# A change to a kernel

A Trainium2 kernel in raw Bass for eight cores. Each change is traced through the code before it is run; then its result is given, and at the end why.

## The inputs

From the reference program:

~~~python
kernel_name = 'mk_seq_preln_d1_jaxref_1024_203db6'
def setup_inputs(seed: int = 0):
    np.random.seed(seed)
    _w = jnp.asarray
    def _L0_attn_setup():
        import jax, jax.numpy as jnp
        import numpy as np
        from math import sqrt
        DIM = 1024
        RANK = 64
        B, T = (4, 4096)
        def _xavier(key, shape):
            fan_in, fan_out = (shape[1], shape[0])
            limit = sqrt(6.0 / (fan_in + fan_out))
            return jax.random.uniform(key, shape, jnp.float32, -limit, limit)
        key = jax.random.key(seed)
        kx, kq, kk, kv = jax.random.split(key, 4)
        return {'x': jax.random.normal(kx, (B, T, DIM), jnp.float32), 'Q': _xavier(kq, (RANK, DIM)), 'K': _xavier(kk, (RANK, DIM)), 'VO': _xavier(kv, (DIM, DIM))}
    _L0_attn_in = _L0_attn_setup()
    def _L0_ffn_setup():
        import jax, jax.numpy as jnp
        import numpy as np
        EPS = 1e-08
        key = jax.random.key(seed)
        kx, kw = jax.random.split(key)
        x = jax.random.normal(kx, (8, 4096, 1024), dtype=jnp.float32)
        weight = jax.random.normal(kw, (1024, 1024), dtype=jnp.float32) * (1.0 / np.sqrt(1024))
        return {'x': x, 'weight': weight}
    _L0_ffn_in = _L0_ffn_setup()
    _d = {
        "L0_attn_x": _L0_attn_in["x"],
        "L0_attn_Q": _L0_attn_in["Q"],
        "L0_attn_K": _L0_attn_in["K"],
        "L0_attn_VO": _L0_attn_in["VO"],
        "L0_ffn_weight": _L0_ffn_in["weight"],
    }
    _x0 = _d["L0_attn_x"]
    _d["L0_attn_x"] = jax.random.normal(jax.random.fold_in(jax.random.key(seed), 1), (4, 4096, 1024), dtype=_x0.dtype)
    del _x0
    return _d
~~~

## The kernel

This version passes the check below. Parts that the changes do not touch are left out, as marked.

~~~python
import numpy as np
import concourse.bass as bass
import concourse.mybir as mybir
from concourse.bass_utils import run_bass_kernel_spmd
from contextlib import ExitStack
F32 = mybir.dt.float32
BF16 = mybir.dt.bfloat16
AX = mybir.AxisListType.X
AF = mybir.ActivationFunctionType
OP = mybir.AluOpType
D = 1024
R = 64
DC = 8
NT = 32
NQ = 16
NG = 8
NB = 4
MAGIC = 12582912.0
S1_EARLY = [(t, j) for j in range(NG) for t in range(4)]
S1_LEAD = [(t, j) for t in range(4, 8) for j in range(NG)]
S1_LATE = [(t, j) for t in range(8, NQ) for j in range(NG)]
S1_ALL = S1_EARLY + S1_LEAD + S1_LATE
S1_BANK = [(2, 3, 6, 7)[s % 4] for s in range(len(S1_EARLY))]
S1_BANK += [4 + s % 4 for s in range(len(S1_LEAD))] + [5 + s % 3 for s in range(len(S1_LATE))]
S1_END = {}
for s, (t, j) in enumerate(S1_ALL):
    S1_END[t // 4] = s + 1
S1_LAG = 6
def s1_bank_free(s):
    return max([u + 1 for u in range(s) if S1_BANK[u] == S1_BANK[s]], default=0)
S1_STEPS = [[] for _ in range(NT + 1)]
for s, (t, j) in enumerate(S1_EARLY):
    S1_STEPS[min(4 * j + 5 + t, NT)].append(s)
def kq_evicted(g):
    return 0 if g < 0 else g + 1 + min(g + 1, NB)
def share(n_items, first, last, slot):
    if not first <= slot <= last:
        return range(0)
    k, n = slot - first, last - first + 1
    return range(n_items * k // n, n_items * (k + 1) // n)
def st_share(n, slot):
    return share(NT, 16, 31, slot) if n == 0 else share(NT, 2, 31, slot)
VO_SLOT = {(t // 4 + 1) * 32 + 8 * (t % 4) + 1: t for t in range(NQ - 4)}
RS_SLOT = {k + 3: t for k, t in VO_SLOT.items()}
AT_SLOT = {k + 7: t for k, t in VO_SLOT.items()}
FF_SLOT = {k + 11: t for k, t in VO_SLOT.items()}
LAST = 32 * NB
WABS_SLOT = {8 + j // 2: (j - 1, j) for j in range(1, DC, 2)}
WTOT_SLOT = 12
WQ_SLOT = {16 + 2 * j: j for j in range(DC)}
TL = NQ - 4
TAIL = [("T", 11), ("V", 12), ("F", 11), ("V", 13), ("V", 14), ("V", 15), ("T", 12), ("F", 12), ("T", 13), ("F", 13),
        ("T", 14), ("F", 14), ("T", 15), ("F", 15)]
PAIRS = [(k, "V", t, 4) for k, t in VO_SLOT.items()] + [(k, "F", t, 4) for k, t in FF_SLOT.items() if k < LAST]
PAIRS = [x[1:] for x in sorted(PAIRS)]
PAIRS += [("V", 12, 2), ("F", 11, 4), ("V", 13, 0), ("V", 14, 4), ("V", 15, 0), ("F", 12, 2), ("F", 13, 4),
          ("F", 14, 2), ("F", 15, 0)]
PAIR_OF = {(kind, t): b for kind, t, b in PAIRS}
def pair_before(kind, t):
    at = [x[:2] for x in PAIRS].index((kind, t))
    same = [x[:2] for x in PAIRS[:at] if x[2] == PAIRS[at][2]]
    return same[-1] if same else None
def build_nc():
    nc = bass.Bass("TRN2", target_bir_lowering=False, dynamic_dma_scratch_size=4096)
    xb = nc.dram_tensor("xb", [128 * NT, D], F32, kind="ExternalInput").ap()
    kq = nc.dram_tensor("kq", [128, DC * 128], F32, kind="ExternalInput").ap()
    vo = nc.dram_tensor("vo", [D, D], F32, kind="ExternalInput").ap()
    wt = nc.dram_tensor("wt", [D, D], F32, kind="ExternalInput").ap()
    y = nc.dram_tensor("y", [128 * NQ, D], F32, kind="ExternalOutput").ap()
    es = ExitStack()
    with es:
        def sb(name, shape, dt=F32):
            return es.enter_context(nc.sbuf_tensor(name, shape, dt))
        def sem(name):
            return es.enter_context(nc.semaphore(name))
        xn = sb("xn", [128, NT * 1024], BF16)
        PT = [sb("PT0", [128, NT * 512], BF16), sb("PT1", [128, NT * 512], BF16)]
        VOc = sb("VOc", [128, DC * 1024], BF16)
        wq = sb("wq", [128, DC * 1024], BF16)
        xkT = sb("xkT", [66, NT * 128], BF16)
        xqT = sb("xqT", [66, NQ * 128], BF16)
        OT = [sb(f"OT{p}", [128, DC * 512], BF16) for p in range(2)]
        hx = [sb(f"hx{p}", [128, D]) for p in range(2)]
        hn = sb("hn", [128, D])
        aq = [sb(f"aq{p}", [128, D], BF16) for p in range(2)]
        aqT = sb("aqT", [128, D], BF16)
        KQT = sb("KQT", [128, DC * 128], BF16)
        ident = sb("ident", [128, 128], BF16)
        ones32 = sb("ones32", [128, 32], BF16)
        onesf = sb("onesf", [128, 128])
# ... lines 91 to 96 left out
        nmr = sb("nmr", [128, NT])
        pmax = sb("pmax", [128, NQ * NG])
        nm = sb("nm", [128, NQ])
        HL = sb("HL", [128, 2 * NQ], BF16)
        ssum = sb("ssum", [128, 512])
        rinv = sb("rinv", [128, NQ])
        asum8 = sb("asum8", [128, 8])
# ... lines 104 to 106 left out
        PT1f = PT[1][:].bitcast(F32)
        xs = [PT1f[:, 1024 * p:1024 * (p + 1)] for p in range(8)]
        xnT = [PT[0][:, 8192 + 4096 * p:8192 + 4096 * (p + 1)] for p in range(2)]
        PT0f = PT[0][:].bitcast(F32)
        hxt = [PT0f[:, 1024 * r:1024 * (r + 1)] for r in range(4)]
        hnt = [PT0f[:, 1024 * r:1024 * (r + 1)] for r in range(4, 8)]
        aTt = [OT[0][:, 1024 * r:1024 * (r + 1)] for r in range(4)]
        def hx_of(t):
            return hx[t % 2][:] if t < TL else hxt[t - TL]
        def aT_of(t):
            return aqT[:] if t < TL else aTt[t - TL]
        pb = [es.enter_context(nc.psum_tensor(f"pb{k}", [128, 512], F32)) for k in range(8)]
# ... lines 119 to 122 left out
        d_r = [sem(f"d_r{p}") for p in range(2)]
        d_o = [sem(f"d_o{p}") for p in range(2)]
        d_t = [sem(f"d_t{r}") for r in range(4)]
        a_hn, v_sc, g_round, a_aq = sem("a_hn"), sem("v_sc"), sem("g_round"), sem("a_aq")
        g_init, g_scaled, g_clip, g_xn = sem("g_init"), sem("g_scaled"), sem("g_clip"), sem("g_xn")
        v_seq = sem("v_seq")
        v_mv, v_nmr, v_s1 = sem("v_mv"), sem("v_nmr"), sem("v_s1")
        a_ln, a_rstd, a_xn, a_xT, a_kq = sem("a_ln"), sem("a_rstd"), sem("a_xn"), sem("a_xT"), sem("a_kq")
        t_xT, t_kq, t_s1 = sem("t_xT"), sem("t_kq"), sem("t_s1")
        v_HL, t_rows, v_rows = sem("v_HL"), sem("t_rows"), sem("v_rows")
        t_st, a_exp, t_pv, a_ot = sem("t_st"), sem("a_exp"), sem("t_pv"), sem("a_ot")
        t_sum, v_ss, t_sr, v_rinv = sem("t_sum"), sem("v_ss"), sem("t_sr"), sem("v_rinv")
        a_wabs, v_wsum, t_wtot, v_ws, a_wq = (sem("a_wabs"), sem("v_wsum"), sem("t_wtot"), sem("v_ws"),
                                              sem("a_wq"))
# ... lines 137 to 148 left out
            def load(t):
                if t >= 2:
                    e.wait_ge(d_o[t % 2], 16 * (t // 2))
                e.dma_start(out=hx[t % 2][:], in_=xb[128 * t:128 * (t + 1), :]).then_inc(d_r[t % 2], 16)
# ... lines 153 to 167 left out
        def _(e):
# ... lines 169 to 181 left out
            for i in range(1, NT, 2):
                e.wait_ge(d_x[i % 8], 16 * (i // 8 + 1))
                e.wait_ge(a_rstd, i // 2 + 1)
                e.tensor_scalar(out=xn[:, 1024 * i:1024 * (i + 1)], in0=xs[i % 8], scalar1=mv[:, 2 * i:2 * i + 1],
                                scalar2=rstd[:, i:i + 1], op0=OP.subtract, op1=OP.mult).then_inc(g_xn, 1)
            e.dma_start(out=VOc[:].rearrange("p (c f) -> p c f", f=1024),
                        in_=vo.rearrange("(c p) f -> p c f", p=128)).then_inc(d_vo, 16)
            e.wait_ge(v_ws, 1)
            for j in range(DC):
                e.tensor_scalar(out=xs[j], in0=xs[j], scalar1=wst[:, 2:3], scalar2=MAGIC,
                                op0=OP.mult, op1=OP.add).then_inc(g_scaled, 1)
                e.wait_ge(g_scaled, j + 1)
                e.tensor_scalar(out=xs[j], in0=xs[j], scalar1=MAGIC + 1.0, scalar2=MAGIC - 1.0,
# ... lines 195 to 201 left out
        def _(e):
            done = [0]
            def own(inst):
                done[0] += 1
                inst.then_inc(v_seq, 1)
            def settle():
                e.wait_ge(v_seq, done[0])
            def half_stats(i, eh):
                p = 12 * (i % 2) + 6 * eh
                own(e.bn_stats(out=st6[:, p:p + 6], in_=xs[i % 8][:, 512 * eh:512 * eh + 512]))
                return done[0]
            def aggregate(i, after):
                p = 12 * (i % 2)
                e.wait_ge(v_seq, after)
                e.bn_aggr(out=mv[:, 2 * i:2 * i + 2], in_=st6[:, p:p + 12]).then_inc(v_mv, 1)
            def shift(k):
                c = slice(2 * k, 2 * k + 2)
                e.wait_ge(a_rstd, k + 1)
                e.scalar_tensor_tensor(out=nmr[:, c], in0=mv[:, 4 * k:4 * k + 4].rearrange("p (t two) -> p t two", two=2)[:, :, 0],
                                       scalar=-1.0, in1=rstd[:, c], op0=OP.mult, op1=OP.mult).then_inc(v_nmr, 1)
            def s1_max(s):
                t, j = S1_ALL[s]
                e.wait_ge(t_s1, s + 1)
                e.reduce_max(out=pmax[:, NG * t + j:NG * t + j + 1], in_=pb[S1_BANK[s]][:], axis=AX).then_inc(v_s1, 1)
            def negmax(n):
                e.wait_ge(v_s1, S1_END[n])
                own(e.tensor_reduce(out=nm[:, 4 * n:4 * n + 4],
                                    in_=pmax[:, 4 * NG * n:4 * NG * (n + 1)].rearrange("p (t j) -> p t j", j=NG),
                                    axis=AX, op=OP.max, negate=True))
                hl = HL[:, 8 * n:8 * n + 8].rearrange("p (t two) -> p t two", two=2)
                settle()
                own(e.tensor_copy(out=hl[:, :, 0], in_=nm[:, 4 * n:4 * n + 4]))
                settle()
                e.tensor_tensor(out=hl[:, :, 1], in0=nm[:, 4 * n:4 * n + 4], in1=hl[:, :, 0],
                                op=OP.subtract).then_inc(v_HL, 1)
            def rows(n):
                e.wait_ge(t_rows, n + 1)
                e.tensor_copy(out=xqT[64:66, 512 * n:512 * n + 512], in_=pb[7][64:66, :]).then_inc(v_rows, 1)
            both = 0
            for i in range(NT):
                e.wait_ge(d_x[i % 8], 16 * (i // 8 + 1))
# ... lines 243 to 250 left out
                if i >= S1_LAG:
                    for s in S1_STEPS[i - S1_LAG]:
                        s1_max(s)
            aggregate(NT - 1, both)
            shift(NT // 2 - 1)
            for now in S1_STEPS[NT - S1_LAG:]:
                for s in now:
                    s1_max(s)
            negmax(0)
            rows(0)
            def weight_scale():
                e.wait_ge(a_wabs, DC)
                e.reduce_sum(out=wst[:, 0:1], in_=asum8[:], axis=AX).then_inc(v_wsum, 1)
                e.wait_ge(t_wtot, 1)
                own(e.tensor_scalar(out=wst[:, 1:2], in0=pb[4][:, 0:1], scalar1=1.0 / (D * D), scalar2=1e-8,
                                    op0=OP.mult, op1=OP.add))
                settle()
                own(e.reciprocal(out=wst[:, 2:3], in_=wst[:, 1:2]))
                e.tensor_scalar_mul(out=wst[:, 3:4], in0=wst[:, 1:2], scalar1=1.0 / 127.0).then_inc(v_ws, 1)
                settle()
            def row_sums(n):
                e.wait_ge(t_sum, n + 1)
                e.tensor_copy(out=ssum[:], in_=pb[7][:]).then_inc(v_ss, 1)
            def row_inv(n):
                e.wait_ge(t_sr, n + 1)
                e.reciprocal(out=rinv[:, 4 * n:4 * n + 4], in_=pb[7][:, 0:4]).then_inc(v_rinv, 1)
            def chain(t):
                p = t % 2
# ... lines 279 to 346 left out
            def out_rows(t):
                h = hx_of(t)
                b = PAIR_OF["F", t]
                e.wait_ge(t_f, t + 1)
                for eh in range(2):
                    c = slice(512 * eh, 512 * eh + 512)
                    e.scalar_tensor_tensor(out=h[:, c], in0=pb[b + eh][:], scalar=tst[:, 8 * t + 7:8 * t + 8],
                                           in1=h[:, c], op0=OP.mult, op1=OP.add).then_inc(v_out, 1)
            for kb in range(NT):
                s1_max(S1_END[0] + kb)
            negmax(1)
            rows(1)
            for n in range(NB):
                for slot in range(8 if n == 0 else 0, 32):
                    k = 32 * n + slot
                    if n == 0:
                        for s in share(2 * NT, 10, 28, slot):
                            s1_max(S1_END[1] + s)
                        if slot == 29:
                            negmax(2)
                            negmax(3)
                        if slot == 31:
                            row_sums(0)
                    if k == WTOT_SLOT:
                        weight_scale()
                    if n >= 1 and slot == 0:
                        row_inv(n - 1)
                    if 1 <= n < 3 and slot == 1:
                        rows(n + 1)
                    if n >= 1 and slot == 4:
                        row_sums(n)
                    if k in VO_SLOT:
# ... lines 379 to 398 left out
        def _(e):
            def rstd_of(k):
                c = slice(2 * k, 2 * k + 2)
                e.wait_ge(v_mv, 2 * k + 2)
                e.activation(out=lnv[:, c], in_=mv[:, 4 * k:4 * k + 4].rearrange("p (t two) -> p t two", two=2)[:, :, 1],
                             func=AF.Ln, bias=eps[:, 0:1]).then_inc(a_ln, 1)
                e.wait_ge(a_ln, k + 1)
                e.activation(out=rstd[:, c], in_=lnv[:, c], func=AF.Exp, scale=-0.5).then_inc(a_rstd, 1)
            def normalise(i):
                e.wait_ge(v_nmr, i // 2 + 1)
                e.activation(out=xn[:, 1024 * i:1024 * (i + 1)], in_=xs[i % 8], func=AF.Identity,
                             bias=nmr[:, i:i + 1], scale=rstd[:, i:i + 1]).then_inc(a_xn, 1)
            def evict_xT(i):
                g, r = divmod(i, 4)
                e.wait_ge(t_xT, i + 1)
                if g >= 2:
                    e.wait_ge(t_kq, g - 1)
                e.copy(out=xnT[g % 2].rearrange("p (c f) -> p c f", f=512)[:, :, 128 * r:128 * r + 128],
                       in_=pbh[4 + i % 2].rearrange("p (c f) -> p c f", f=128)).then_inc(a_xT, 1)
            def evict_kq(g):
                e.wait_ge(t_kq, g + 1)
                e.copy(out=xkT[0:64, 512 * g:512 * g + 512], in_=pb[g % 2][0:64, :]).then_inc(a_kq, 1)
                if g < NB:
                    e.mul(out=xqT[0:64, 512 * g:512 * g + 512], in_=pb[g % 2][64:128, :],
                          mul=1.0 / 32.0).then_inc(a_kq, 1)
            e.wait_ge(g_init, 8)
            rstd_of(0)
            for i in range(NT):
                if i % 2 == 0 and i + 2 < NT:
# ... lines 428 to 431 left out
                    evict_xT(i - 1)
                if i >= 5 and i % 4 == 1:
                    evict_kq(i // 4 - 1)
            evict_xT(NT - 1)
            evict_kq(NG - 1)
            def exps(n, kb):
                e.wait_ge(t_st, NT * n + kb + 1)
                if n == 1 and kb % 4 == 0:
                    e.wait_ge(a_wq, kb // 4 + 1)
                if n >= 2 and kb == 0:
                    e.wait_ge(t_pv, DC * (n - 1))
                    e.wait_ge(t_sum, n - 1)
                e.activation(out=PT[n % 2][:, 512 * kb:512 * kb + 512], in_=pb[2 + kb % 2][:],
                             func=AF.Exp).then_inc(a_exp, 1)
            def evict_ot(n, c):
                e.wait_ge(t_pv, DC * n + c + 1)
                if n >= 2 and c == 0:
                    e.wait_ge(t_vo, 4 * (n - 1))
                e.copy(out=OT[n % 2][:, 512 * c:512 * c + 512], in_=pb[c % 2][:]).then_inc(a_ot, 1)
            def weight_abs(j):
                e.wait_ge(d_w[j], 16)
                if j:
                    e.wait_ge(a_wabs, j)
                e.activation(out=hn[:], in_=xs[j], func=AF.Abs, accum_out=asum8[:, j:j + 1]).then_inc(a_wabs, 1)
            def weight_quant(j):
                e.wait_ge(g_clip, j + 1)
                e.activation(out=wq[:, 1024 * j:1024 * (j + 1)], in_=xs[j], func=AF.Copy, bias=-MAGIC).then_inc(a_wq, 1)
            def rstd2(t):
                s = tst[:, 8 * t:8 * t + 8]
                e.wait_ge(v_mv2, t + 1)
                e.activation(out=s[:, 3:4], in_=s[:, 1:2], func=AF.Ln, bias=eps[:, 0:1]).then_inc(a_ln2, 1)
                e.wait_ge(a_ln2, t + 1)
                e.activation(out=s[:, 3:4], in_=s[:, 3:4], func=AF.Exp, scale=-0.5).then_inc(a_rstd2, 1)
            def evict_aT(t):
                e.wait_ge(t_aT, t + 1)
                if t < TL:
                    if t:
                        e.wait_ge(t_f, t)
                else:
                    e.wait_ge(t_vo, TL)
                e.copy(out=aT_of(t), in_=pbh[6]).then_inc(a_aT, 1)
            def rounded(t):
                e.wait_ge(g_round, t - TL + 1)
                e.wait_ge(t_aT, t - 1)
                e.activation(out=aq[t % 2][:], in_=hnt[t - TL], func=AF.Copy, bias=-MAGIC).then_inc(a_aq, 1)
            def centre(t):
                e.wait_ge(v_mv2, t + 1)
                e.activation(out=hnt[t - TL], in_=hxt[t - TL], func=AF.Identity, bias=tst[:, 8 * t:8 * t + 1],
                             scale=-1.0).then_inc(a_hn, 1)
            for kb in range(NT):
                exps(0, kb)
            evict_ot(0, 0)
            evict_ot(0, 1)
            for n in range(NB):
                for slot in range(8 if n == 0 else 0, 32):
                    k = 32 * n + slot
                    if slot % 4 == 3:
                        evict_ot(n, slot // 4)
                    if k in WQ_SLOT:
                        weight_quant(WQ_SLOT[k])
# ... lines 492 to 519 left out
        def _(e):
            def xpose(i):
                e.wait_ge((a_xn, g_xn)[i % 2], i // 2 + 1)
                if i >= 2:
                    e.wait_ge(a_xT, i - 1)
                for j in range(DC):
                    last = e.transpose(pbh[4 + i % 2][:, 128 * j:128 * j + 128],
                                       xn[:, 1024 * i + 128 * j:1024 * i + 128 * j + 128], ident[:])
                last.then_inc(t_xT, 1)
            def project(g):
                e.wait_ge(a_xT, 4 * g + 4)
                if g >= 2:
                    e.wait_ge(a_kq, kq_evicted(g - 2))
                for c in range(DC):
                    last = e.matmul(pb[g % 2][:], KQT[:, 128 * c:128 * c + 128], xnT[g % 2][:, 512 * c:512 * c + 512],
                                    start=(c == 0), stop=(c == DC - 1))
                last.then_inc(t_kq, 1)
            def s1(s):
                t, j = S1_ALL[s]
                e.wait_ge(a_kq, kq_evicted(max(t // 4, j)))
                if s1_bank_free(s):
                    e.wait_ge(v_s1, s1_bank_free(s))
                e.matmul(pb[S1_BANK[s]][:], xqT[0:66, 128 * t:128 * t + 128], xkT[0:66, 512 * j:512 * j + 512],
                         start=True, stop=True).then_inc(t_s1, 1)
            def rows(n):
                e.wait_ge(v_HL, n + 1)
                if n >= 2:
                    e.wait_ge(v_rinv, n - 1)
                for r in range(4):
                    t = 4 * n + r
                    last = e.matmul(pb[7][64:66, 128 * r:128 * r + 128], HL[:, 2 * t:2 * t + 2], ident[:],
                                    start=True, stop=True)
                last.then_inc(t_rows, 1)
            def st(n, kb):
                e.wait_ge(v_rows, n + 1)
                if NT * n + kb >= 2:
                    e.wait_ge(a_exp, NT * n + kb - 1)
                else:
                    e.wait_ge(v_s1, max(u + 1 for u in range(len(S1_EARLY)) if S1_BANK[u] == 2 + kb))
                e.matmul(pb[2 + kb % 2][:], xkT[0:66, 128 * kb:128 * kb + 128], xqT[0:66, 512 * n:512 * n + 512],
                         start=True, stop=True).then_inc(t_st, 1)
            def pv(n, c, kb):
                if kb == 0 and DC * n + c >= 2:
                    e.wait_ge(a_ot, DC * n + c - 1)
                if c < 1:
                    e.wait_ge(a_exp, NT * n + kb + 1)
                last = e.matmul(pb[c % 2][:], xn[:, 1024 * kb + 128 * c:1024 * kb + 128 * c + 128],
                                PT[n % 2][:, 512 * kb:512 * kb + 512], start=(kb == 0), stop=(kb == NT - 1))
                if kb == NT - 1:
                    last.then_inc(t_pv, 1)
            def sums(n):
                if n == 0:
                    e.wait_ge(v_s1, len(S1_ALL))
                elif n < 3:
                    e.wait_ge(v_rows, n + 2)
                else:
                    e.wait_ge(v_rinv, n)
                for r in range(8):
                    for q in range(4):
                        last = e.matmul(pb[7][32 * q:32 * q + 32, :], ones32[:],
                                        PT[n % 2][:, 512 * (4 * r + q):512 * (4 * r + q) + 512],
                                        start=(r == 0), stop=(r == 7))
                last.then_inc(t_sum, 1)
            def sum_rows(n):
                e.wait_ge(v_ss, n + 1)
                for r in range(4):
                    last = e.matmul(pb[7][:, r:r + 1], ssum[:, 128 * r:128 * r + 128], sel[:], start=True, stop=True)
                last.then_inc(t_sr, 1)
            def pair_free(kind, t):
                prev = pair_before(kind, t)
                if prev is None:
                    e.wait_ge(v_ws, 1)
                elif prev[0] == "V":
                    e.wait_ge(v_hop, 2 * prev[1] + 2)
                else:
                    e.wait_ge(v_out, 2 * prev[1] + 2)
            def proj_out(t):
# ... lines 597 to 599 left out
                if t == 0:
                    e.wait_ge(d_vo, 16)
                for c in range(DC):
                    e.wait_ge(a_ot, DC * n + c + 1)
                    for eh in range(2):
                        last = e.matmul(pb[b + eh][:], OT[n % 2][:, 512 * c + 128 * r:512 * c + 128 * r + 128],
                                        VOc[:, 1024 * c + 512 * eh:1024 * c + 512 * eh + 512],
                                        start=(c == 0), stop=(c == DC - 1))
                last.then_inc(t_vo, 1)
            def apose(t):
                if t < TL:
                    e.wait_ge(v_aq, t + 1)
                else:
                    e.wait_ge(a_aq, t - TL + 1)
                if t:
                    e.wait_ge(a_aT, t)
                for j in range(DC):
                    last = e.transpose(pbh[6][:, 128 * j:128 * j + 128], aq[t % 2][:, 128 * j:128 * j + 128], ident[:])
                last.then_inc(t_aT, 1)
            def ffn(t):
                b = PAIR_OF["F", t]
                e.wait_ge(a_aT, t + 1)
                if t == 0:
                    e.wait_ge(a_wq, DC)
                pair_free("F", t)
                for j in range(DC):
                    for oh in range(2):
                        last = e.matmul(pb[b + oh][:], aT_of(t)[:, 128 * j:128 * j + 128],
                                        wq[:, 1024 * j + 512 * oh:1024 * j + 512 * oh + 512],
                                        start=(j == 0), stop=(j == DC - 1))
                last.then_inc(t_f, 1)
# ... lines 631 to 635 left out
                    project(i // 4 - 1)
                for s in S1_STEPS[i]:
                    s1(s)
            project(NG - 1)
            for s in S1_STEPS[NT]:
                s1(s)
            rows(0)
            st(0, 0)
            st(0, 1)
            for kb in range(NT):
                pv(0, 0, kb)
                pv(0, 1, kb)
                if kb + 2 < NT:
                    st(0, kb + 2)
                s1(S1_END[0] + kb)
            for n in range(NB):
                for slot in range(8 if n == 0 else 0, 32):
                    k = 32 * n + slot
                    now = share(2 * NT, 10, 28, slot) if n == 0 else range(0)
                    for kb in range(8):
                        pv(n, slot // 4, 8 * (slot % 4) + kb)
                        if kb % 2 == 1 and kb // 2 < len(now):
                            s1(S1_END[1] + now[kb // 2])
                    if n == 0:
                        if slot == 9:
                            rows(1)
                            e.wait_ge(v_rows, 2)
                        if slot == 31:
                            sums(0)
                    if k == WTOT_SLOT:
                        e.wait_ge(v_wsum, 1)
                        e.matmul(pb[4][:, 0:1], onesf[:], wst[:, 0:1], start=True, stop=True).then_inc(t_wtot, 1)
                    if n >= 1 and slot == 0:
                        sum_rows(n - 1)
                    if 1 <= n < 3 and slot == 1:
                        rows(n + 1)
                    if n >= 1 and slot == 4:
                        sums(n)
                    if n + 1 < NB:
# ... lines 675 to 691 left out
_NC_CACHE = {}
def get_nc():
    if "nc" not in _NC_CACHE:
        _NC_CACHE["nc"] = build_nc()
    return _NC_CACHE["nc"]
# ... lines 697 to 719 left out
~~~

## The check

Each version is built for the chip and then run in the instruction-level simulator with its race detector on. The run must end, and the outputs must be finite and agree with the reference within bounds. A version can fail by a data race, a semaphore race, a deadlock, NaN or inf, wrong values, a read of memory that it has not written, or a refusal by the build. The simulator fills memory that was never written with NaN and refuses most reads of bytes that still belong to an earlier tile.

## Change 1, to the kernel above

~~~diff
--- before.py
+++ after.py
@@ -17,27 +17,42 @@
 NB = 4
 MAGIC = 12582912.0
 S1_EARLY = [(t, j) for j in range(NG) for t in range(4)]
-S1_LEAD = [(t, j) for t in range(4, 8) for j in range(NG)]
-S1_LATE = [(t, j) for t in range(8, NQ) for j in range(NG)]
-S1_ALL = S1_EARLY + S1_LEAD + S1_LATE
-S1_BANK = [(2, 3, 6, 7)[s % 4] for s in range(len(S1_EARLY))]
-S1_BANK += [4 + s % 4 for s in range(len(S1_LEAD))] + [5 + s % 3 for s in range(len(S1_LATE))]
+S1_LATE = [(t, j) for t in range(4, NQ) for j in range(NG)]
+S1_ALL = S1_EARLY + S1_LATE
+S1_LEAD = 20
+S1_BANK = [(2, 3, 6, 7)[s % 4] for s in range(12)] + [6 + s % 2 for s in range(20)]
+S1_BANK += [(4, 6, 7)[s % 3] for s in range(S1_LEAD)] + [5 + s % 3 for s in range(64 - S1_LEAD)] + [7] * 32
 S1_END = {}
 for s, (t, j) in enumerate(S1_ALL):
     S1_END[t // 4] = s + 1
-S1_LAG = 6
+S1_LAG = 5
+SPLIT = 12
+ROWS_STEP = 17
+ST_STEP = {18 + kb // 3: range(3 * (kb // 3), 3 * (kb // 3) + 3) for kb in range(SPLIT)}
+PV_STEP = {20 + r: range(3 * r, 3 * r + 3) for r in range(4)}
+PV_STEP.update({24 + r: range(12 + 8 * r, 20 + 8 * r) for r in range(8)})
+PV_REST = 76
 def s1_bank_free(s):
     return max([u + 1 for u in range(s) if S1_BANK[u] == S1_BANK[s]], default=0)
 S1_STEPS = [[] for _ in range(NT + 1)]
 for s, (t, j) in enumerate(S1_EARLY):
-    S1_STEPS[min(4 * j + 5 + t, NT)].append(s)
+    S1_STEPS[min(4 * j + 5 + (t // 2 if j < 3 else t), NT)].append(s)
 def kq_evicted(g):
-    return 0 if g < 0 else g + 1 + min(g + 1, NB)
+    return 0 if g < 0 else g + 2 + min(g + 1, NB)
 def share(n_items, first, last, slot):
     if not first <= slot <= last:
         return range(0)
     k, n = slot - first, last - first + 1
     return range(n_items * k // n, n_items * (k + 1) // n)
+def s1_share(n, slot):
+    if n == 0 and slot < 12:
+        return [len(S1_EARLY) + S1_LEAD + 3 * (slot - 8) + k for k in range(3)]
+    if n == 0:
+        return [len(S1_EARLY) + 32 + k for k in share(32, 12, 29, slot)]
+    late = [5, 6, 7, 8, 13, 14, 15, 16, 21, 22, 23, 24, 29, 30, 31]
+    if n == 1 and slot in late:
+        return [len(S1_EARLY) + 64 + k for k in share(32, 0, len(late) - 1, late.index(slot))]
+    return []
 def st_share(n, slot):
     return share(NT, 16, 31, slot) if n == 0 else share(NT, 2, 31, slot)
 VO_SLOT = {(t // 4 + 1) * 32 + 8 * (t % 4) + 1: t for t in range(NQ - 4)}
@@ -97,6 +112,9 @@
         nmr = sb("nmr", [128, NT])
         pmax = sb("pmax", [128, NQ * NG])
         nm = sb("nm", [128, NQ])
+        nm1 = sb("nm1", [128, 4])
+        fdif = sb("fdif", [128, 4])
+        fexp = sb("fexp", [128, 4])
         HL = sb("HL", [128, 2 * NQ], BF16)
         ssum = sb("ssum", [128, 512])
         rinv = sb("rinv", [128, NQ])
@@ -107,10 +125,13 @@
         PT1f = PT[1][:].bitcast(F32)
         xs = [PT1f[:, 1024 * p:1024 * (p + 1)] for p in range(8)]
         xnT = [PT[0][:, 8192 + 4096 * p:8192 + 4096 * (p + 1)] for p in range(2)]
+        O1 = [wq[:].bitcast(F32)[:, 512 * c:512 * (c + 1)] for c in range(DC - 1)] + [hn[:, 512:1024]]
+        factor = hn[:, 0:512]
         PT0f = PT[0][:].bitcast(F32)
         hxt = [PT0f[:, 1024 * r:1024 * (r + 1)] for r in range(4)]
         hnt = [PT0f[:, 1024 * r:1024 * (r + 1)] for r in range(4, 8)]
         aTt = [OT[0][:, 1024 * r:1024 * (r + 1)] for r in range(4)]
+        xq_of = [aqT[0:66, 0:512]] + [xqT[0:66, 512 * n:512 * n + 512] for n in range(1, NB)]
         def hx_of(t):
             return hx[t % 2][:] if t < TL else hxt[t - TL]
         def aT_of(t):
@@ -123,6 +144,8 @@
         d_r = [sem(f"d_r{p}") for p in range(2)]
         d_o = [sem(f"d_o{p}") for p in range(2)]
         d_t = [sem(f"d_t{r}") for r in range(4)]
+        t_o1, a_o1, g_o1, v_ot, v_fd, a_fx, v_D, t_F, a_F = (sem("t_o1"), sem("a_o1"), sem("g_o1"), sem("v_ot"), sem("v_fd"), sem("a_fx"),
+                                                       sem("v_D"), sem("t_F"), sem("a_F"))
         a_hn, v_sc, g_round, a_aq = sem("a_hn"), sem("v_sc"), sem("g_round"), sem("a_aq")
         g_init, g_scaled, g_clip, g_xn = sem("g_init"), sem("g_scaled"), sem("g_clip"), sem("g_xn")
         v_seq = sem("v_seq")
@@ -186,6 +209,10 @@
                                 scalar2=rstd[:, i:i + 1], op0=OP.subtract, op1=OP.mult).then_inc(g_xn, 1)
             e.dma_start(out=VOc[:].rearrange("p (c f) -> p c f", f=1024),
                         in_=vo.rearrange("(c p) f -> p c f", p=128)).then_inc(d_vo, 16)
+            e.wait_ge(a_F, 1)
+            for c in range(DC):
+                e.wait_ge(a_o1, c + 1)
+                e.tensor_tensor(out=O1[c], in0=O1[c], in1=factor, op=OP.mult).then_inc(g_o1, 1)
             e.wait_ge(v_ws, 1)
             for j in range(DC):
                 e.tensor_scalar(out=xs[j], in0=xs[j], scalar1=wst[:, 2:3], scalar2=MAGIC,
@@ -223,20 +250,38 @@
                 t, j = S1_ALL[s]
                 e.wait_ge(t_s1, s + 1)
                 e.reduce_max(out=pmax[:, NG * t + j:NG * t + j + 1], in_=pb[S1_BANK[s]][:], axis=AX).then_inc(v_s1, 1)
+            def high_low(n, src):
+                hl = HL[:, 8 * n:8 * n + 8].rearrange("p (t two) -> p t two", two=2)
+                settle()
+                own(e.tensor_copy(out=hl[:, :, 0], in_=src))
+                settle()
+                e.tensor_tensor(out=hl[:, :, 1], in0=src, in1=hl[:, :, 0], op=OP.subtract).then_inc(v_HL, 1)
             def negmax(n):
                 e.wait_ge(v_s1, S1_END[n])
                 own(e.tensor_reduce(out=nm[:, 4 * n:4 * n + 4],
                                     in_=pmax[:, 4 * NG * n:4 * NG * (n + 1)].rearrange("p (t j) -> p t j", j=NG),
                                     axis=AX, op=OP.max, negate=True))
-                hl = HL[:, 8 * n:8 * n + 8].rearrange("p (t two) -> p t two", two=2)
-                settle()
-                own(e.tensor_copy(out=hl[:, :, 0], in_=nm[:, 4 * n:4 * n + 4]))
-                settle()
-                e.tensor_tensor(out=hl[:, :, 1], in0=nm[:, 4 * n:4 * n + 4], in1=hl[:, :, 0],
-                                op=OP.subtract).then_inc(v_HL, 1)
-            def rows(n):
-                e.wait_ge(t_rows, n + 1)
-                e.tensor_copy(out=xqT[64:66, 512 * n:512 * n + 512], in_=pb[7][64:66, :]).then_inc(v_rows, 1)
+                high_low(n, nm[:, 4 * n:4 * n + 4])
+            def negmax_first():
+                e.wait_ge(v_s1, SPLIT)
+                own(e.tensor_reduce(out=nm1[:], in_=pmax[:, 0:4 * NG].rearrange("p (t j) -> p t j", j=NG)[:, :, 0:SPLIT // 4],
+                                    axis=AX, op=OP.max, negate=True))
+                high_low(0, nm1[:])
+            def rows(n, nth, bank):
+                e.wait_ge(t_rows, nth)
+                e.tensor_copy(out=xq_of[n][64:66, :], in_=pb[bank][64:66, :]).then_inc(v_rows, 1)
+            def factors():
+                e.tensor_tensor(out=fdif[:], in0=nm[:, 0:4], in1=nm1[:], op=OP.subtract).then_inc(v_fd, 1)
+            def factor_diagonals():
+                e.wait_ge(a_fx, 1)
+                for r in range(4):
+                    e.tensor_scalar(out=ssum[:, 128 * r:128 * r + 128], in0=ident[:], scalar1=fexp[:, r:r + 1],
+                                    scalar2=None, op0=OP.mult).then_inc(v_D, 1)
+            def join(c):
+                e.wait_ge(t_pv, c + 1)
+                e.wait_ge(g_o1, c + 1)
+                e.tensor_tensor(out=OT[0][:, 512 * c:512 * c + 512], in0=pb[c % 2][:], in1=O1[c],
+                                op=OP.add).then_inc(v_ot, 1)
             both = 0
             for i in range(NT):
                 e.wait_ge(d_x[i % 8], 16 * (i // 8 + 1))
@@ -251,13 +296,19 @@
                 if i >= S1_LAG:
                     for s in S1_STEPS[i - S1_LAG]:
                         s1_max(s)
+                        if s == SPLIT - 1:
+                            negmax_first()
+                if i == ROWS_STEP + S1_LAG:
+                    rows(0, 1, 0)
             aggregate(NT - 1, both)
             shift(NT // 2 - 1)
             for now in S1_STEPS[NT - S1_LAG:]:
                 for s in now:
                     s1_max(s)
             negmax(0)
-            rows(0)
+            factors()
+            rows(0, 2, 3)
+            factor_diagonals()
             def weight_scale():
                 e.wait_ge(a_wabs, DC)
                 e.reduce_sum(out=wst[:, 0:1], in_=asum8[:], axis=AX).then_inc(v_wsum, 1)
@@ -270,7 +321,12 @@
                 settle()
             def row_sums(n):
                 e.wait_ge(t_sum, n + 1)
-                e.tensor_copy(out=ssum[:], in_=pb[7][:]).then_inc(v_ss, 1)
+                if n == 0:
+                    own(e.tensor_tensor(out=ssum[:], in0=pb[6][:], in1=factor, op=OP.mult))
+                    settle()
+                    e.tensor_tensor(out=ssum[:], in0=pb[7][:], in1=ssum[:], op=OP.add).then_inc(v_ss, 1)
+                else:
+                    e.tensor_copy(out=ssum[:], in_=pb[7][:]).then_inc(v_ss, 1)
             def row_inv(n):
                 e.wait_ge(t_sr, n + 1)
                 e.reciprocal(out=rinv[:, 4 * n:4 * n + 4], in_=pb[7][:, 0:4]).then_inc(v_rinv, 1)
@@ -352,27 +408,35 @@
                     c = slice(512 * eh, 512 * eh + 512)
                     e.scalar_tensor_tensor(out=h[:, c], in0=pb[b + eh][:], scalar=tst[:, 8 * t + 7:8 * t + 8],
                                            in1=h[:, c], op0=OP.mult, op1=OP.add).then_inc(v_out, 1)
-            for kb in range(NT):
-                s1_max(S1_END[0] + kb)
-            negmax(1)
-            rows(1)
+            for k in range(S1_LEAD):
+                s1_max(len(S1_EARLY) + k)
+            join(0)
+            join(1)
             for n in range(NB):
                 for slot in range(8 if n == 0 else 0, 32):
                     k = 32 * n + slot
+                    if n < 2:
+                        for s in s1_share(n, slot):
+                            s1_max(s)
+                            if s + 1 == S1_END[1]:
+                                negmax(1)
                     if n == 0:
-                        for s in share(2 * NT, 10, 28, slot):
-                            s1_max(S1_END[1] + s)
-                        if slot == 29:
+                        if slot == 13:
+                            rows(1, 3, 4)
+                        if slot % 4 == 3 and slot >= 11:
+                            join(slot // 4)
+                        if slot == 30:
                             negmax(2)
-                            negmax(3)
                         if slot == 31:
                             row_sums(0)
+                    if k == 64:
+                        negmax(3)
                     if k == WTOT_SLOT:
                         weight_scale()
                     if n >= 1 and slot == 0:
                         row_inv(n - 1)
                     if 1 <= n < 3 and slot == 1:
-                        rows(n + 1)
+                        rows(n + 1, n + 3, 7)
                     if n >= 1 and slot == 4:
                         row_sums(n)
                     if k in VO_SLOT:
@@ -417,10 +481,24 @@
                        in_=pbh[4 + i % 2].rearrange("p (c f) -> p c f", f=128)).then_inc(a_xT, 1)
             def evict_kq(g):
                 e.wait_ge(t_kq, g + 1)
-                e.copy(out=xkT[0:64, 512 * g:512 * g + 512], in_=pb[g % 2][0:64, :]).then_inc(a_kq, 1)
+                e.copy(out=xkT[0:64, 512 * g:512 * g + 512], in_=pb[1][0:64, :]).then_inc(a_kq, 1)
                 if g < NB:
-                    e.mul(out=xqT[0:64, 512 * g:512 * g + 512], in_=pb[g % 2][64:128, :],
+                    e.mul(out=xqT[0:64, 512 * g:512 * g + 512], in_=pb[1][64:128, :],
                           mul=1.0 / 32.0).then_inc(a_kq, 1)
+                if g == 0:
+                    e.mul(out=aqT[0:64, 0:512], in_=pb[1][64:128, :], mul=1.0 / 32.0).then_inc(a_kq, 1)
+            def exps(n, kb):
+                e.wait_ge(t_st, NT * n + kb + 1)
+                if n == 1 and kb % 4 == 0:
+                    e.wait_ge(a_wq, kb // 4 + 1)
+                if n >= 2 and kb == 0:
+                    e.wait_ge(t_pv, DC * (n - 1))
+                    e.wait_ge(t_sum, n - 1)
+                e.activation(out=PT[n % 2][:, 512 * kb:512 * kb + 512], in_=pb[2 + kb % 2][:],
+                             func=AF.Exp).then_inc(a_exp, 1)
+            def evict_o1(c):
+                e.wait_ge(t_o1, c + 1)
+                e.copy(out=O1[c], in_=pb[0][:]).then_inc(a_o1, 1)
             e.wait_ge(g_init, 8)
             rstd_of(0)
             for i in range(NT):
@@ -432,17 +510,21 @@
                     evict_xT(i - 1)
                 if i >= 5 and i % 4 == 1:
                     evict_kq(i // 4 - 1)
+                for kb in ST_STEP.get(i - 1, []):
+                    exps(0, kb)
+                for u in PV_STEP.get(i - 1, []):
+                    if u % SPLIT == SPLIT - 1:
+                        evict_o1(u // SPLIT)
             evict_xT(NT - 1)
+            for u in PV_STEP[NT - 1]:
+                if u % SPLIT == SPLIT - 1:
+                    evict_o1(u // SPLIT)
             evict_kq(NG - 1)
-            def exps(n, kb):
-                e.wait_ge(t_st, NT * n + kb + 1)
-                if n == 1 and kb % 4 == 0:
-                    e.wait_ge(a_wq, kb // 4 + 1)
-                if n >= 2 and kb == 0:
-                    e.wait_ge(t_pv, DC * (n - 1))
-                    e.wait_ge(t_sum, n - 1)
-                e.activation(out=PT[n % 2][:, 512 * kb:512 * kb + 512], in_=pb[2 + kb % 2][:],
-                             func=AF.Exp).then_inc(a_exp, 1)
+            for u in range(PV_REST, SPLIT * DC):
+                if u % SPLIT == SPLIT - 1:
+                    evict_o1(u // SPLIT)
+            e.wait_ge(v_fd, 1)
+            e.activation(out=fexp[:], in_=fdif[:], func=AF.Exp).then_inc(a_fx, 1)
             def evict_ot(n, c):
                 e.wait_ge(t_pv, DC * n + c + 1)
                 if n >= 2 and c == 0:
@@ -452,9 +534,10 @@
                 e.wait_ge(d_w[j], 16)
                 if j:
                     e.wait_ge(a_wabs, j)
-                e.activation(out=hn[:], in_=xs[j], func=AF.Abs, accum_out=asum8[:, j:j + 1]).then_inc(a_wabs, 1)
+                e.activation(out=aq[0][:], in_=xs[j], func=AF.Abs, accum_out=asum8[:, j:j + 1]).then_inc(a_wabs, 1)
             def weight_quant(j):
                 e.wait_ge(g_clip, j + 1)
+                e.wait_ge(v_ot, min(j + 1, DC - 1))
                 e.activation(out=wq[:, 1024 * j:1024 * (j + 1)], in_=xs[j], func=AF.Copy, bias=-MAGIC).then_inc(a_wq, 1)
             def rstd2(t):
                 s = tst[:, 8 * t:8 * t + 8]
@@ -478,14 +561,16 @@
                 e.wait_ge(v_mv2, t + 1)
                 e.activation(out=hnt[t - TL], in_=hxt[t - TL], func=AF.Identity, bias=tst[:, 8 * t:8 * t + 1],
                              scale=-1.0).then_inc(a_hn, 1)
-            for kb in range(NT):
+            exps(0, SPLIT)
+            exps(0, SPLIT + 1)
+            e.wait_ge(t_F, 1)
+            e.copy(out=factor, in_=pb[5][:]).then_inc(a_F, 1)
+            for kb in range(SPLIT + 2, NT):
                 exps(0, kb)
-            evict_ot(0, 0)
-            evict_ot(0, 1)
             for n in range(NB):
                 for slot in range(8 if n == 0 else 0, 32):
                     k = 32 * n + slot
-                    if slot % 4 == 3:
+                    if n and slot % 4 == 3:
                         evict_ot(n, slot // 4)
                     if k in WQ_SLOT:
                         weight_quant(WQ_SLOT[k])
@@ -528,10 +613,10 @@
                 last.then_inc(t_xT, 1)
             def project(g):
                 e.wait_ge(a_xT, 4 * g + 4)
-                if g >= 2:
-                    e.wait_ge(a_kq, kq_evicted(g - 2))
+                if g >= 1:
+                    e.wait_ge(a_kq, kq_evicted(g - 1))
                 for c in range(DC):
-                    last = e.matmul(pb[g % 2][:], KQT[:, 128 * c:128 * c + 128], xnT[g % 2][:, 512 * c:512 * c + 512],
+                    last = e.matmul(pb[1][:], KQT[:, 128 * c:128 * c + 128], xnT[g % 2][:, 512 * c:512 * c + 512],
                                     start=(c == 0), stop=(c == DC - 1))
                 last.then_inc(t_kq, 1)
             def s1(s):
@@ -541,44 +626,72 @@
                     e.wait_ge(v_s1, s1_bank_free(s))
                 e.matmul(pb[S1_BANK[s]][:], xqT[0:66, 128 * t:128 * t + 128], xkT[0:66, 512 * j:512 * j + 512],
                          start=True, stop=True).then_inc(t_s1, 1)
-            def rows(n):
-                e.wait_ge(v_HL, n + 1)
-                if n >= 2:
-                    e.wait_ge(v_rinv, n - 1)
+            def rows(n, nth, bank):
+                e.wait_ge(v_HL, nth)
                 for r in range(4):
                     t = 4 * n + r
-                    last = e.matmul(pb[7][64:66, 128 * r:128 * r + 128], HL[:, 2 * t:2 * t + 2], ident[:],
+                    last = e.matmul(pb[bank][64:66, 128 * r:128 * r + 128], HL[:, 2 * t:2 * t + 2], ident[:],
                                     start=True, stop=True)
                 last.then_inc(t_rows, 1)
             def st(n, kb):
-                e.wait_ge(v_rows, n + 1)
+                if n:
+                    e.wait_ge(v_rows, n + 2)
+                else:
+                    e.wait_ge(v_rows, 1 if kb < SPLIT else 2)
                 if NT * n + kb >= 2:
                     e.wait_ge(a_exp, NT * n + kb - 1)
                 else:
-                    e.wait_ge(v_s1, max(u + 1 for u in range(len(S1_EARLY)) if S1_BANK[u] == 2 + kb))
-                e.matmul(pb[2 + kb % 2][:], xkT[0:66, 128 * kb:128 * kb + 128], xqT[0:66, 512 * n:512 * n + 512],
+                    e.wait_ge(v_s1, SPLIT)
+                e.matmul(pb[2 + kb % 2][:], xkT[0:66, 128 * kb:128 * kb + 128], xq_of[n],
                          start=True, stop=True).then_inc(t_st, 1)
+            def pv_first(u):
+                c, kb = divmod(u, SPLIT)
+                if kb == 0 and c:
+                    e.wait_ge(a_o1, c)
+                if c == 0:
+                    e.wait_ge(a_exp, kb + 1)
+                last = e.matmul(pb[0][:], xn[:, 1024 * kb + 128 * c:1024 * kb + 128 * c + 128],
+                                PT[0][:, 512 * kb:512 * kb + 512], start=(kb == 0), stop=(kb == SPLIT - 1))
+                if kb == SPLIT - 1:
+                    last.then_inc(t_o1, 1)
             def pv(n, c, kb):
-                if kb == 0 and DC * n + c >= 2:
-                    e.wait_ge(a_ot, DC * n + c - 1)
+                first = SPLIT if n == 0 else 0
+                if kb == first:
+                    if n == 0:
+                        if c == 0:
+                            e.wait_ge(a_o1, DC)
+                        elif c == 1:
+                            e.wait_ge(a_kq, kq_evicted(NG - 1))
+                        else:
+                            e.wait_ge(v_ot, c - 1)
+                    elif n == 1 and c < 2:
+                        e.wait_ge(v_ot, DC - 1 + c)
+                    else:
+                        e.wait_ge(a_ot, DC * (n - 1) + c - 1)
                 if c < 1:
                     e.wait_ge(a_exp, NT * n + kb + 1)
                 last = e.matmul(pb[c % 2][:], xn[:, 1024 * kb + 128 * c:1024 * kb + 128 * c + 128],
-                                PT[n % 2][:, 512 * kb:512 * kb + 512], start=(kb == 0), stop=(kb == NT - 1))
+                                PT[n % 2][:, 512 * kb:512 * kb + 512], start=(kb == first), stop=(kb == NT - 1))
                 if kb == NT - 1:
                     last.then_inc(t_pv, 1)
             def sums(n):
                 if n == 0:
-                    e.wait_ge(v_s1, len(S1_ALL))
+                    e.wait_ge(v_s1, S1_END[2])
+                    for r in range(SPLIT // 4):
+                        for q in range(4):
+                            e.matmul(pb[6][32 * q:32 * q + 32, :], ones32[:],
+                                     PT[0][:, 512 * (4 * r + q):512 * (4 * r + q) + 512],
+                                     start=(r == 0), stop=(r == SPLIT // 4 - 1))
                 elif n < 3:
-                    e.wait_ge(v_rows, n + 2)
+                    e.wait_ge(v_rows, n + 3)
                 else:
                     e.wait_ge(v_rinv, n)
-                for r in range(8):
+                first = SPLIT // 4 if n == 0 else 0
+                for r in range(first, 8):
                     for q in range(4):
                         last = e.matmul(pb[7][32 * q:32 * q + 32, :], ones32[:],
                                         PT[n % 2][:, 512 * (4 * r + q):512 * (4 * r + q) + 512],
-                                        start=(r == 0), stop=(r == 7))
+                                        start=(r == first), stop=(r == 7))
                 last.then_inc(t_sum, 1)
             def sum_rows(n):
                 e.wait_ge(v_ss, n + 1)
@@ -600,7 +713,10 @@
                 if t == 0:
                     e.wait_ge(d_vo, 16)
                 for c in range(DC):
-                    e.wait_ge(a_ot, DC * n + c + 1)
+                    if n == 0:
+                        e.wait_ge(v_ot, c + 1)
+                    else:
+                        e.wait_ge(a_ot, DC * (n - 1) + c + 1)
                     for eh in range(2):
                         last = e.matmul(pb[b + eh][:], OT[n % 2][:, 512 * c + 128 * r:512 * c + 128 * r + 128],
                                         VOc[:, 1024 * c + 512 * eh:1024 * c + 512 * eh + 512],
@@ -636,30 +752,50 @@
                     project(i // 4 - 1)
                 for s in S1_STEPS[i]:
                     s1(s)
+                if i == ROWS_STEP:
+                    rows(0, 1, 0)
+                for kb in ST_STEP.get(i, []):
+                    st(0, kb)
+                for u in PV_STEP.get(i, []):
+                    pv_first(u)
             project(NG - 1)
+            for u in range(PV_REST, PV_REST + 8):
+                pv_first(u)
             for s in S1_STEPS[NT]:
                 s1(s)
-            rows(0)
-            st(0, 0)
-            st(0, 1)
-            for kb in range(NT):
+            for u in range(PV_REST + 8, SPLIT * DC):
+                pv_first(u)
+            rows(0, 2, 3)
+            st(0, SPLIT)
+            st(0, SPLIT + 1)
+            for kb in range(SPLIT, NT):
                 pv(0, 0, kb)
                 pv(0, 1, kb)
+                if kb == SPLIT + 1:
+                    e.wait_ge(v_D, 4)
+                    e.matmul(pb[5][:], onesf[:], ssum[:], start=True, stop=True).then_inc(t_F, 1)
                 if kb + 2 < NT:
                     st(0, kb + 2)
-                s1(S1_END[0] + kb)
+                s1(len(S1_EARLY) + kb - SPLIT)
+            e.wait_ge(a_F, 1)
             for n in range(NB):
                 for slot in range(8 if n == 0 else 0, 32):
                     k = 32 * n + slot
-                    now = share(2 * NT, 10, 28, slot) if n == 0 else range(0)
-                    for kb in range(8):
-                        pv(n, slot // 4, 8 * (slot % 4) + kb)
-                        if kb % 2 == 1 and kb // 2 < len(now):
-                            s1(S1_END[1] + now[kb // 2])
+                    now = s1_share(n, slot)
                     if n == 0:
-                        if slot == 9:
-                            rows(1)
-                            e.wait_ge(v_rows, 2)
+                        mine = range(SPLIT + 5 * (slot % 4), SPLIT + 5 * (slot % 4) + 5)
+                    else:
+                        mine = range(8 * (slot % 4), 8 * (slot % 4) + 8)
+                    for at, kb in enumerate(mine):
+                        pv(n, slot // 4, kb)
+                        if at % 2 == 1 and at // 2 < len(now):
+                            s1(now[at // 2])
+                    for s in now[len(mine) // 2:]:
+                        s1(s)
+                    if n == 0:
+                        if slot == 13:
+                            e.wait_ge(v_ws, 1)
+                            rows(1, 3, 4)
                         if slot == 31:
                             sums(0)
                     if k == WTOT_SLOT:
@@ -668,7 +804,8 @@
                     if n >= 1 and slot == 0:
                         sum_rows(n - 1)
                     if 1 <= n < 3 and slot == 1:
-                        rows(n + 1)
+                        e.wait_ge(v_rinv, n)
+                        rows(n + 1, n + 3, 7)
                     if n >= 1 and slot == 4:
                         sums(n)
                     if n + 1 < NB:
~~~

### Trace

1. The diff, hunk by hunk.
 - Constants: early scores use banks 2, 3, 6, 7, then 6, 7. Twenty lead scores use 4, 6, 7. The next 44 use 5 to 7, and the last 32 use `[7] * 32`. `kq_evicted`, the lag, `s1_share` and the split schedule are new or altered.
 - Buffers: `nm1`, `fdif`, `fexp` (48 bytes together), `O1` over `wq` and half of `hn`, `factor` over the other half, `xq_of[0]` over `aqT`.
 - Nine new semaphores.
 - GpSimd: scales `O1` by `factor`.
 - VectorE: `negmax_first`, numbered `rows`, `factors`, `join`, two-part `row_sums(0)`, new s1 slots.
 - ScalarE: `exps` and `evict_o1` inside the front loop, third `a_kq` increment, `fexp`, `factor`, `weight_abs` output to `aq[0]`.
 - TensorE: project in bank 1 only, `pv_first` in bank 0, factor matmul in bank 5, split `sums(0)`, new s1 slots, and the `v_rinv` wait moved.

2. Does `kq_evicted` match the increments? Group 0 gives 3, groups 1 to 3 give 2 each, and 4 to 7 give 1 each: 3, 5, 7, 9, 10 ... 13. The formula `g + 2 + min(g + 1, NB)` gives 3, 5, 7, 9, 10 ... 13. It agrees.

3. Front loop. Scores 0 to 11 fall at steps 5, 5, 6, 6, 9, 9, 10, 10, 13, 13, 14, 14. With lag 5, VectorE takes score 11 at i=19 and calls `negmax_first`, so `v_HL` = 1. TensorE at step 17 issues its score, then `rows(0, 1, 0)` waits for that. VectorE answers at i=22 with `v_rows` = 1. `st(0, 0)` at step 18 waits for it; ScalarE first needs that score at i=19. VectorE at i=22 needs nothing from ScalarE after i=18 in the printed lines, so no cycle shows there. At step 20 `st(0, 8)` needs `a_exp` 7, and ScalarE at i=21 runs `evict_kq(4)` before `exps(0, 6)`; this requires that `project(4)` was issued at step 20, before the st. Its condition is in a left-out line, so no verdict is drawn.

4. Buffers of the first half. `exps(0, 0..11)` fill `PT[0]` columns below 6144, while `xnT` begins at 8192, so they are disjoint. Bank 0 holds rows, then `pv_first`; `st` waited on `v_rows` 1 first. Is bank 3 free for `rows(0, 2, 3)`? `pv_first(11)` has waited `a_exp` 12, so the reads of bank 3 are over. Second use of `HL[:, 0:8]`: VectorE passed `t_rows` 1 before rewriting it.

5. Factor path. `factors` follows the settled `nm` and `nm1`; ScalarE waits `v_fd`; VectorE waits `a_fx`; TensorE waits `v_D` 4; ScalarE copies bank 5 to `factor`; GpSimd waits `a_F` and `a_o1`. GpSimd touches SBUF only. Bank 5 was evicted because `project(7)` waits `a_xT` 32, and later bank-5 scores follow `e.wait_ge(a_F, 1)`. Each VectorE instruction, `row_sums(0)` included, has one PSUM input.

6. `wq` against `O1`: `weight_quant(j)` covers exactly `O1[j]` for j below 7 and waits `v_ot` j+1. Quant 6 is at slot 28 and `join(6)` at slot 27, so progress holds. `weight_abs` no longer writes `hn`, where `factor` and `O1[7]` live.

7. Bank 4 in the n=0 slots. Its last lead score is index 50. By slot 12, score 55 has waited for `v_s1` 53, so the total may use bank 4. `rows(1, 3, 4)` waits `v_ws` 1. The `v_HL` numbering is 1 first, 2 for group 0, 3 for group 1 (slot 11), 4 for group 2, 5 for group 3 at k=64; `rows(n + 1, n + 3, 7)` asks for 4 and 5. This matches.

8. `sums(0)` waits `v_s1` 96 = `S1_END[2]`, so banks 6 and 7 are clear of scores 0 to 95. `sum_rows(0)` waits `v_ss` 1; `rows(2, 4, 7)` waits `v_rinv` 1 and `v_HL` 4. `sums(1)` waits `v_rows` 4. Bank 7 is handed over correctly up to there.

9. The 32 last scores all use bank 7 in n=1, beginning at slot 5. At n=1 slot 4 TensorE runs `sums(1)` into `pb[7]` and raises `t_sum` to 2. VectorE then runs `e.tensor_copy(out=ssum[:], in_=pb[7][:]).then_inc(v_ss, 1)`. At slot 5, `s1_share(1, 5)` gives `share(32, 0, 14, 0)` = two items, scores 96 and 97. TensorE issues `pv(1, 1, 8)`, `pv(1, 1, 9)`, then `s1(96)` into `pb[7]` with start=True. What holds `s1(96)` until the copy is over?

10. Its own waits: `a_kq` 13, long met, and `s1_bank_free(96)`. Indices 93, 94, 95 are late items 41, 42, 43, with banks 7, 5, 6. So the wait is `v_s1` ≥ 94, met since `sums(0)` passed 96. Neither names `v_ss`.

11. Could another TensorE wait cover it? Between the two, `st_share(1, 4)` gives kb=2: `st(2, 2)` waits `v_rows` 4 (VectorE slot 1, before the copy) and `a_exp` 65. That exponential needs `t_st`, `t_pv` 8 and `t_sum` 1, none from the copy. `pv` at slot 5 has kb=8 and c=1, so it waits for nothing. The tables put proj at k=33 and 41, apose at 40, ffn at 44; none falls at 36 or 37. The wait `v_ss` ≥ 2 stands only in `sum_rows(1)` at n=2 slot 0. So the copy of bank 7 and the write by `s1(96)` are unordered. The Trainium skill's PSUM page says two engines on one bank and quadrant at once raise a collision, and that the hardware does not arbitrate.

12. The other end shows the same gap. `s1(127)` is issued at n=1 slot 31 and VectorE reads it with `s1_max(127)`. `sum_rows(1)` at n=2 slot 0 writes `pb[7][:, r:r + 1]` after waiting only `v_ss` 2, which came near slot 4. Intervening `pv(2, 0, kb)` waits are `a_ot` and `a_exp`; nothing needs `v_s1` 128. `rows(3, 5, 7)`, which does depend on it through `v_HL`, comes a slot later.

13. In the old code no score used bank 7 after `sums(0)`, which waited `v_s1` for all of `S1_ALL`. The change lowers that to `S1_END[2]` and adds no matching `v_ss` wait.

14. Weighing: the unseen `project` condition stays open, and the other printed changes close. The missing order between `row_sums(1)` and `s1(96)` on bank 7 exists on every schedule, with a second one at n=2 slot 0. The forecast is a report by the race detector on `pb[7]`.

Verdict before the run: it fails with a data race (chance of passing: 6 in 100).

### Result

The version failed with a data race.

~~~text
PsumBankConflict: PSUM bank conflict (core 0): DVE READ(pb7) and the earlier PE WRITE(pb7) both use PSUM bank 7, partitions 0-31, and nothing orders them: the earlier instruction is PE instruction #884 and engine DVE is only synchronized with PE instructions through #881.
Prior Instruction I-3452 :  PE Matmult out=[dt.float32@pb7_set:[[512, 128], [1, 512]]] in=[dt.bfloat16@xkT_set:[[4096, 66], [1, 512]], dt.bfloat16@xqT_set+1536:[[2048, 66], [1, 128]]] start_tensor_calc=True stop_tensor_calc=True tile_size=(128, 128) tile_position=(0, 0)  update:S[t_s1]++1
Current Instruction I-815 : DVE TensorCopy out=[dt.float32@ssum_set:[[512, 128], [1, 512]]] in=[dt.float32@pb7_set:[[512, 128], [1, 512]]]  update:S[v_ss]++1
~~~

## Trying a fix

Step 11 found this fault. PE Matmult I-3452 (#884) reads `xqT` from column 1536, hence t=12, j=0: score 96. It writes `pb7` beside the DVE copy I-815, which knows PE only through #881. `s1(96)` needs `v_ss` 2; step 12's twin in `sum_rows(1)` needs `v_s1` 128.

~~~diff
--- before.py
+++ after.py
@@ -623,4 +623,6 @@
                 t, j = S1_ALL[s]
                 e.wait_ge(a_kq, kq_evicted(max(t // 4, j)))
+                if s == S1_END[2]:
+                    e.wait_ge(v_ss, 2)
                 if s1_bank_free(s):
                     e.wait_ge(v_s1, s1_bank_free(s))
@@ -696,4 +698,6 @@
             def sum_rows(n):
                 e.wait_ge(v_ss, n + 1)
+                if n == 1:
+                    e.wait_ge(v_s1, len(S1_ALL))
                 for r in range(4):
                     last = e.matmul(pb[7][:, r:r + 1], ssum[:, 128 * r:128 * r + 128], sel[:], start=True, stop=True)
~~~

Score 96 then follows the copy of bank 7, and the row sums of group 1 follow the last score's read. VectorE reaches the copy in slot 4 and score 127's read in slot 31 using TensorE work already issued, so no cycle shows in printed lines. The new risk is a cycle through left-out chain or tail lines, or a later fault that the first report hid. The other printed bank and buffer handovers close, so passing is likely. Chance of passing: 84 in 100.

The patched version passed the check.

The run confirms that the check passes with both waits and finds no deadlock; the patched version was not run on a chip. The patch cures the fault. TensorE now holds score 96 and the `pv` matmuls behind it until the copy ends. The first wait could also stand in the slot loop before slot 5's scores. No run tested either hunk alone, so the need for the `sum_rows(1)` wait rests on the code.

## Why change 1 failed

Two engines that use one PSUM bank in the same 32-partition quadrant must be ordered, for example by a wait on the earlier use or through a chain of other waits; that TensorE issues the score after `sums(1)` says nothing of VectorE's copy. The passing kernel was protected by `e.wait_ge(v_s1, len(S1_ALL))` in `sums(0)`: no score came after it.

A chip could be harmed too (not run): the Trainium skill's PSUM page says such a pair, when it overlaps in time, raises a collision and the read mostly gets wrong data, and a score landing first would replace the sums.

The trace in hindsight. The forecast was right, and by the true cause. Steps 9 to 11 decided it. Step 10 has one false number: score 96 is (12, 0), so `kq_evicted(max(t // 4, j))` is `kq_evicted(3)` and its wait is `a_kq` 9, not 13. That wait is long met too, so the step's conclusion stands. The result settles step 14's forecast of a report on `pb[7]`. Step 12's second gap, `sum_rows(1)` against the read of score 127, was not reported before the patch; the patched version closes it with `e.wait_ge(v_s1, len(S1_ALL))`. Step 3 left open a `project` condition in left-out lines; the patched version ran to its end without a deadlock there. Step 11 also rests partly on left-out lines near `if n + 1 < NB:`, and the message bears it out.

To carry over. When a change lets matmuls use a PSUM bank after the point where an earlier wait once ended their use, check that each later write of that bank is ordered, directly or through other waits, after another engine's last use of what the bank then holds in the same quadrants.
